# A change to a kernel

A Trainium2 kernel in raw Bass for eight cores. Each change is traced through the code before it is run; then its result is given, and at the end why.

## The inputs

The reference program's inputs, by name, type and shape, before any split over the cores:

~~~text
x: float32 [16, 56, 56, 384]
L0_conv_w_h: float32 [384, 384]
L0_conv_b_h: float32 [384]
L0_conv_w_c: float32 [384, 384]
L0_conv_b_c: float32 [384]
L0_conv_w_r1: float32 [384, 96]
L0_conv_b_r1: float32 [96]
L0_conv_w_r2: float32 [96, 1152]
L0_conv_b_r2: float32 [1152]
L0_conv_w_p: float32 [384, 384]
L0_conv_b_p: float32 [384]
~~~

## The kernel

This version passes the check below. Parts that the changes do not touch are left out, as marked.

~~~python
import numpy as np
import concourse.bass as bass
from concourse import mybir
from contextlib import ExitStack
WINDOW_W, WINDOW_C = 5, 20
LOW, HIGH = WINDOW_C // 2, WINDOW_C - WINDOW_C // 2 - 1
SHIFT_PERIOD = 8
SHIFTS = (-2, -1, 0, 1, 2, 1, 0, -1)
MOVED = tuple(r for r in range(SHIFT_PERIOD) if SHIFTS[r])
STILL = tuple(r for r in range(SHIFT_PERIOD) if not SHIFTS[r])
GROUPS = 32
EPS = 1e-5
TINY = 2.0 ** -63
P = 128
CORES = 8
ERF_TOP = (-2.72614225801306e-10, 2.77068142495902e-08, -2.10102402082508e-06, -5.69250639462346e-05,
           -7.34990630326855e-04, -2.95459980854025e-03, -1.60960333262415e-02)
ERF_LOW = (0.0, 0.0, -1.45660718464996e-05, -2.13374055278905e-04, -1.68282697438203e-03,
           -7.37332916720468e-03, -1.42647390514189e-02)
def geometry(shape):
    B, H, W, C = shape
    g = dict(B=B, H=H, W=W, C=C, KT=C // P, NPX=H * W, ROWS=8)
    g["PITCH"] = W + 2
    g["CHUNKS"] = H // g["ROWS"]
    g["CPX"] = g["ROWS"] * W
    return g
def edge_rows(C):
    KT, rows, at = C // P, [], 0
    for k in range(KT - 1):
        rows.append((k, P - LOW, LOW, at))
        at += LOW
    for k in range(1, KT):
        rows.append((k, 0, HIGH, at))
        at += HIGH
    return rows, at
def channel_slabs(C):
    KT, each = C // P, P // SHIFT_PERIOD
    def block(t, r):
        return [t * P + q * SHIFT_PERIOD + r for q in range(each)]
    last = [block(KT - 1, r) for r in MOVED]
    more = SHIFT_PERIOD - len(MOVED)
    slabs = [sum([block(t, r) for r in MOVED] + last[more * t:more * (t + 1)], []) for t in range(KT - 1)]
    rest = sum(last[more * (KT - 1):], [])
    return slabs, rest, [c for c in range(C) if c % SHIFT_PERIOD in STILL]
def constant_blob(g):
    C, KT, W, H = g["C"], g["KT"], g["W"], g["H"]
    blobs, at = ([], []), {}
    def put(name, a, blob=0):
        full = np.zeros((P, a.shape[1]), np.float32)
        full[:a.shape[0]] = a
        n = sum(b.shape[1] for b in blobs[blob])
        blobs[blob].append(full)
        at[name] = (n, n + a.shape[1])
# ... lines 54 to 61 left out
    slabs, rest, _ = channel_slabs(C)
# ... lines 63 to 70 left out
    rows, _ = edge_rows(C)
# ... lines 72 to 83 left out
    lost = np.stack([s <= -1, s <= -2, s >= 2, s >= 1], 1).astype(np.float64)
# ... lines 85 to 87 left out
    consts, ones = (np.concatenate(b, 1) for b in blobs)
    ones = np.ascontiguousarray(ones).view(np.uint16)[:, 1::2]
    return [np.ascontiguousarray(consts), np.ascontiguousarray(ones).view(np.float32)], at
class Steps:
    def __init__(self, eng, sem, per_image, image):
        self.eng, self.sem, self.per, self.base, self.k = eng, sem, per_image, per_image * image, 0
    def __call__(self, ins):
        self.k += 1
        ins.then_inc(self.sem, 1)
    def settle(self):
        self.eng.wait_ge(self.sem, self.base + self.k)
    def then(self, ins):
        self(ins)
        self.settle()
    def end(self):
        assert self.k == self.per, (self.k, self.per)
def build(nc, g, at, xT, whT, whsT, wcT, w_p, w_r1, w_r2, b_h, b_c, b_p, b_r1, b_r2, blob, ones, outT):
    f32, f16, bf16 = mybir.dt.float32, mybir.dt.float16, mybir.dt.bfloat16
    ALU, ACT, AX = mybir.AluOpType, mybir.ActivationFunctionType, mybir.AxisListType
    B, H, W, C, KT, NPX = (g[k] for k in ("B", "H", "W", "C", "KT", "NPX"))
    ROWS, CHUNKS, CPX, PITCH = (g[k] for k in ("ROWS", "CHUNKS", "CPX", "PITCH"))
    assert B == 2
    CQ = w_r1.shape[1]
    BANK = 512
    HALO = 2 * W
    SLAB = ROWS * PITCH
    LEAD = WINDOW_W
    WS = 64.0
    GM = KT * CHUNKS
    NF = 2 * KT
    SLOT = (0, 1, 2, 0, 1, 2, 1)
    SLOTS = 3
    USES = [SLOT.count(s) for s in range(SLOTS)]
    slabs, rest, still = channel_slabs(C)
    FULL, REST = len(slabs), len(rest)
    REST_K = 3 * REST
    NH = FULL * P + REST_K
    EACH = P // SHIFT_PERIOD
    STILL_AT, STILL_STEP = STILL[0], STILL[1] - STILL[0]
    XG0, XG1, XH, XA = 14, 13, 14, 11
    READS = (6, 5, 4, 0, 1, 2, 3)
    STAGED = (4, 5, 6)
    AHEAD = 2
    EDGES, EDGE_N = edge_rows(C)
    LOWROW = P // 2
    EDGE_K = LOWROW + EDGE_N
# ... lines 134 to 136 left out
    with ctx:
        def sb(name, shape, dt=f32):
            return ctx.enter_context(nc.sbuf_tensor(name, shape, dt))
        def sem(name):
            return ctx.enter_context(nc.semaphore(name))
        cst = sb("cst", [P, blob.shape[1]])
        one16 = sb("one16", [P, 2 * ones.shape[1]], bf16)
# ... lines 144 to 146 left out
        wc = sb("wc", [P, KT, C])
        wcg = sb("wcg", [P, KT, C])
        r_h = sb("r_h", [P, KT, CQ])
        r_c = sb("r_c", [P, KT, CQ])
        cols = sb("cols", [P, 3, KT])
# ... lines 152 to 165 left out
        low = sb("low", [P, 2, 2, KT, SLAB], bf16)
# ... lines 167 to 170 left out
        first_x = [xin[:, c, :, :] for c in range(2)]
# ... lines 172 to 202 left out
        gA = sb("gA", [P, KT])
        gB = sb("gB", [P, KT])
        u = sb("u", [P, KT])
        u16 = sb("u16", [P, KT, 2], f16)
        u2 = sb("u2", [P, KT])
        bsum = sb("bsum", [P, KT])
        yb = sb("yb", [P, KT])
        lost = sb("lost", [P, KT])
        bias2 = sb("bias2", [P, KT])
        tinyc = sb("tinyc", [P, 1])
        ps_m = [ctx.enter_context(nc.psum_tensor(f"ps_m{s}", [P, BANK], f32)) for s in range(2)]
        ps_num = [ctx.enter_context(nc.psum_tensor(f"ps_num{s}", [P, BANK], f32)) for s in range(KT)]
        ps_den = [ctx.enter_context(nc.psum_tensor(f"ps_den{s}", [P, BANK], f32)) for s in range(2)]
        ps_p = ctx.enter_context(nc.psum_tensor("ps_p", [P, BANK], f32))
# ... lines 217 to 219 left out
        S_N, E_N = 2 * KT * SLAB, 2 * SLAB
        XG_N = 2 * KT * (LEAD + SLAB)
        second = [spare[:, 4 * S_N + e * XG_N:4 * S_N + (e + 1) * XG_N].bitcast(f32).rearrange("p (t n) -> p t n", t=KT)
                  for e in range(2)]
        def rows_buffer(done):
            return second if done >= CHUNKS and (done - CHUNKS) % 2 == 0 else (xg, xq)
        def rows_last(done):
            if done == CHUNKS:
                return 0
            return done if done < CHUNKS else done - 1
# ... lines 230 to 235 left out
        def buffer(done):
            return buffers[done % 2 if done < CHUNKS else (2, 3, 1, 0)[(done - CHUNKS) % 4]]
        def last_use(done):
            return max((d for d in range(done) if buffer(d)[0] is buffer(done)[0]), default=None)
        def lent(t, start, n, parts=P):
            return x1T[0:parts, t, start:start + n]
        def by_tile(a):
            return a.rearrange("p (t n) -> p t n", t=KT)
# ... lines 244 to 246 left out
        def k(name, parts=P):
            a, b = at[name]
            return cst[0:parts, a:b]
        def k16(name):
            a, b = at[name]
            return one16[:, a:b]
# ... lines 253 to 259 left out
        def rows_of(a, lead):
            return a[:, lead:lead + SLAB].rearrange("p (r w) -> p r w", w=PITCH)[:, :, 0:W]
        def all_rows(t):
            return t[:, :, LEAD:LEAD + SLAB].rearrange("p t (r w) -> p t r w", w=PITCH)[:, :, :, 0:W]
        def high(a):
            return a.bitcast(bf16).rearrange("p (n h) -> p n h", h=2)[:, :, 1]
        def windows(a):
            return a.rearrange("p (r w) -> p r w", w=PITCH)[:, :, WINDOW_W // 2:WINDOW_W // 2 + W]
        def shifted(eng, slot, times):
            eng.wait_ge(s_sh[slot], 16 * len(MOVES) * times)
            eng.wait_ge(s_shr[slot], 16 * len(REST_MOVES) * times)
        def folded(c):
            return (REST_K if c == FULL else P), (KT + c if c < KT else c - KT)
        def staged(img, d):
            return img > 0 and d in STAGED
        def x_chunk(img, d, part):
            if staged(img, d):
                return stg[:, STAGED.index(d), :, part, :]
            return hl[:, :, part, HALO + d * CPX:HALO + (d + 1) * CPX]
        def x_loaded(img, c):
            return xin[:, c % 2, :, :] if img else first_x[c]
        def x1_all(img, c):
            if img and c < AHEAD:
                return xin[:, c, :, :]
            a = (c - AHEAD if img else c) * CPX
            return x1T[:, :, a:a + CPX]
        def x1_chunk(img, kt, c):
            return x1_all(img, c)[:, kt, :]
        s_const = sem("const_loaded")
        s_w = sem("branch_weights_loaded")
        s_wc = sem("w_c_loaded")
        s_ws = sem("w_h_in_slab_order_loaded")
        s_w2 = sem("w_r2_loaded")
        s_wp = sem("w_p_loaded")
        s_bias = sem("biases_loaded")
        s_one = sem("zeros_and_ones_loaded")
        s_zero = sem("zeros_written")
        s_sR = sem("setup_products")
        s_rw = sem("mean_path_weights_written")
        s_sRc = sem("setup_products_copied")
        s_whi = sem("weights_high_written")
        s_wlo = sem("weights_low_written")
        s_x0 = [sem(f"first_x_loaded{c}") for c in range(CHUNKS)]
        s_x = [sem(f"x_loaded{s}") for s in range(2)]
        s_wsc = sem("weights_scaled")
        s_pl = sem("first_x_low_written")
        s_hi = sem("x_high_written")
        s_pf = sem("x_low_and_stats_written")
        s_sh = [sem(f"shifted_loaded{s}") for s in range(SLOTS)]
        s_shr = [sem(f"shifted_rest_loaded{s}") for s in range(SLOTS)]
        s_pad = sem("pads_written")
        s_c0 = sem("x_stat_steps")
# ... lines 312 to 364 left out
        s_out = sem("out_written")
        s_last = sem("last_out_stored")
        s_st = [sem(f"out_stored{b}") for b in range(2)]
        def wait(eng, s, value):
            if value > 0:
                eng.wait_ge(s, value)
        ROUND_READ = ("read:0 read:1 read:2 read:3 read:4 read:5 read:6 moments0 lost norm0 hidden gate bias",)
        ROUND_FOLD = ("fold:0 fold:1 fold:2 fold:3 fold:4 fold:5",)
        ROUND_FIRST = (
            "project:0.0 keep:0.0 read:0 project:0.1 keep:0.1 project:0.2 keep:0.2 read:1",
            "project:1.0 keep:1.0 read:2 project:1.1 keep:1.1 project:1.2 keep:1.2",
            "project:2.0 keep:2.0 read:3 project:2.1 keep:2.1 project:2.2 keep:2.2",
            "project:3.0 keep:3.0 read:4 project:3.1 keep:3.1 read:5 project:3.2 keep:3.2",
            "project:4.0 keep:4.0 read:6 project:4.1 keep:4.1 moments0 lost project:4.2 keep:4.2",
# ... lines 379 to 381 left out
        ROUND_BOTH = (
# ... lines 383 to 388 left out
        LEFT = CHUNKS - 1
        ROUND_LAST = (
# ... lines 391 to 395 left out
        BY_CHUNK = ("norm", "window", "energy", "edge", "tile")
        def items(words, i):
            for word in " ".join(words).split():
                word, _, img = word.partition("@")
                what, _, at_ = word.partition(":")
                c, _, n = at_.partition(".")
                c, n = int(c or 0), int(n or 0)
                if what not in BY_CHUNK or c < CHUNKS:
                    yield (what, c, n), int(img or i)
        def rounds(do):
            for words, i in ((ROUND_READ, -1), (ROUND_FOLD, 0), (ROUND_FIRST, 0), (ROUND_BOTH, 1), (ROUND_LAST, 2)):
                for it, img in items(words, i):
                    do(it, img)
        PARTED = [(wr2, wr16[:, 0, :], wr16[:, 1, :]), (wp_in, wp16[:, :, 0, :], wp16[:, :, 1, :])]
        EARLY = 2
        BY_ACT = 1
        BY_POOL = (0, 1, 2, 4, 5, 6)
        block = ctx.enter_context(nc.Block())
        def shift(eng, i, c, moves, ready):
            same = [d for d in range(CHUNKS) if SLOT[d] == SLOT[c]]
            prev = [d for d in same if d < c]
            if prev:
                eng.wait_ge(s_mm, GM * i + KT * (prev[-1] + 1))
            elif i:
                eng.wait_ge(s_mm, GM * (i - 1) + KT * (same[-1] + 1))
            for place, row, parts, tiles, src_parts in moves:
                a = HALO + c * CPX - SHIFTS[place] * W
                eng.dma_start(sh[row:row + EACH, SLOT[c], parts, 2:2 + CPX],
                              hl[place:P:SHIFT_PERIOD, tiles, src_parts, a:a + CPX]).then_inc(ready[SLOT[c]], 16)
        MOVES, REST_MOVES = [], []
        for j, place in enumerate(MOVED):
# ... lines 427 to 432 left out
                    REST_MOVES.append((place, copy * REST + more * EACH, 2 * FULL, FULL, part))
        def shifts(eng, what, c, n, i, moves, ready):
            if what == "moments0" and i < 0:
                eng.wait_ge(s_pf, CHUNKS)
                eng.wait_ge(s_pl, len(BY_POOL))
                shift(eng, 0, 1, moves, ready)
            elif what == "hidden":
                eng.wait_ge(s_pad, i + 2)
                shift(eng, i + 1, 0, moves, ready)
                if i < 0:
                    shift(eng, 0, 2, moves, ready)
            elif what == "shift":
                eng.wait_ge(s_pf, CHUNKS * (i + 2))
                shift(eng, i + 1, c, moves, ready)
            elif what == "staged":
                shift(eng, i, 1, moves, ready)
            elif what == "project" and n == KT - 1:
                for d in [d for d in range(c + 1, CHUNKS) if SLOT[d] == SLOT[c]][:1]:
                    if i:
                        eng.wait_ge(s_stc, 16 * len(STAGED))
                    shift(eng, i, d, moves, ready)
        @block.sync
        def _(sp):
            def load_x(c):
                sp.dma_start(first_x[c], x_v[0, READS[c]]).then_inc(s_x0[c], 16)
            def load_w(dst, src, ready):
                sp.dma_start(dst, src.rearrange("(t p) n -> p t n", p=P)).then_inc(ready, 16)
            for c in range(4):
                load_x(c)
            load_w(wh_in, whT, s_w)
            load_w(wr1, w_r1, s_w)
            for c in range(4, CHUNKS):
                load_x(c)
            sp.dma_start(cst[:, :], blob).then_inc(s_const, 16)
            sp.dma_start(one16[:, :].bitcast(f32), ones).then_inc(s_one, 16)
            load_w(wc[:, :, :], wcT, s_wc)
            for n, b in enumerate((b_h, b_c, b_p)):
                sp.dma_start(cols[:, n, :], b.rearrange("(t p) -> p t", p=P),
                             allow_slow_non_contiguous=True).then_inc(s_bias, 16)
            sp.dma_start(br1[:, :], b_r1.rearrange("(p o) -> p o", o=1),
                         allow_slow_non_contiguous=True).then_inc(s_bias, 16)
            sp.dma_start(wr2, w_r2).then_inc(s_w2, 16)
            sp.dma_start(br2[:, :, :], b_r2.rearrange("(t p s) -> p t s", p=P, s=3)).then_inc(s_bias, 16)
            load_w(wp_in, w_p, s_wp)
            load_w(wh[:, :, :], whsT, s_ws)
            def do(it, i):
                what, c, n = it
                if what == "read" and i >= 0 and c + 2 < CHUNKS:
                    img = i + 1
                    sp.wait_ge(s_pf, CHUNKS * img + c + 1)
                    sp.dma_start(xin[:, c % 2, :, :], x_v[img, READS[c + 2]]).then_inc(s_x[c % 2], 16)
                elif what == "fold" and i == 0 and c == NF - 1:
                    sp.wait_ge(s_f, NF)
                    for r in range(2):
                        sp.dma_start(xin[:, r, :, :], x_v[1, READS[r]]).then_inc(s_x[r], 16)
                elif what == "staged":
                    sp.wait_ge(s_mm, GM * i)
                    for m, d in enumerate(STAGED):
                        a = HALO + d * CPX
                        sp.dma_start(hl[:, :, :, a:a + CPX], stg[:, m, :, :, :]).then_inc(s_stc, 16)
                elif what == "energy":
                    done = CHUNKS * (i - 1) + c
                    if i == B:
                        sp.wait_ge(s_zero, 4 + 2 + 2)
                    wait(sp, s_el, done - 1)
                    sp.wait_ge(s_sq, done + 1)
                    sp.wait_ge(s_tap, done + 1)
                    for kt, first, count, row in EDGES:
                        sp.dma_start(buffer(done)[2][row:row + count, :, :],
                                     buffer(done)[0][first:first + count, :, kt, :]).then_inc(s_e[done % 2], 16)
                elif what == "tile" and CHUNKS * (i - 1) + c == CHUNKS * B - 1:
                    sp.wait_ge(s_out, KT * (CHUNKS * B - 1) + n + 1)
                    sp.dma_start(out_v[i - 1, c][:, n, :], x1_chunk(i - 1, n, c)).then_inc(s_last, 16)
                elif what == "tile" and n == KT - 1:
                    done = CHUNKS * (i - 1) + c
                    sp.wait_ge(s_out, KT * (done + 1))
                    sp.dma_start(out_v[i - 1, c], x1_all(i - 1, c)).then_inc(s_st[done % 2], 16)
                shifts(sp, what, c, n, i, MOVES, s_sh)
# ... lines 511 to 514 left out
        def rows_free(eng, done):
            wait(eng, s_q, rows_last(done))
            wait(eng, s_s, KT * rows_last(done))
            if done == CHUNKS:
                eng.wait_ge(s_zero, 4 + 2 + 2)
        def rows_ready(eng, done, kt):
            last = done - CHUNKS
            if done == 0:
                eng.wait_ge(s_xp, kt + 1)
            elif last < 0:
                eng.wait_ge(s_xg, KT * (done - 1) + kt + 1)
            elif kt < BY_ACT:
                eng.wait_ge(s_xg, KT * (CHUNKS - 1) + BY_ACT * last + kt + 1)
            else:
                eng.wait_ge(s_xp, KT + (KT - BY_ACT) * last + kt - BY_ACT + 1)
        def normalise(ops, i, c, tiles, ready):
            done = CHUNKS * (i - 1) + c
            for kt in tiles:
                ops.tensor_scalar(rows_of(rows_buffer(done)[0][:, kt], LEAD),
                                  x1_chunk(i - 1, kt, c).rearrange("p (r w) -> p r w", w=W),
                                  rs1[:, kt:kt + 1], nb1[:, kt:kt + 1], ALU.mult, ALU.add).then_inc(ready, 1)
        @block.gpsimd
        def _(pool):
# ... lines 538 to 541 left out
            def do(it, i):
                what, c, n = it
                if what == "energy" and i < B:
                    done = CHUNKS * (i - 1) + c
                    S = buffer(done)[0]
                    for q, final in ((0, s_sq), (1, s_tap)):
                        pool.wait_ge(final, done + 1)
                        flat = S[:, q, :, :].rearrange("p t n -> p (t n)")
                        nc.gpsimd.tensor_tensor(buffer(done)[1][:, q, :, :].rearrange("p t n -> p (t n)"), flat,
                                                high(flat), ALU.subtract).then_inc(s_lo, 1)
                elif what == "moments1" and i == B:
                    pool.wait_ge(s_mm, GM * B)
                    for free in [*second, *(ed for _, _, ed in buffers[2:])]:
                        nc.gpsimd.memset(free, 0.0).then_inc(s_zero, 1)
                elif what == "norm":
                    pool.wait_ge(s_c1, XG1 * i)
                    rows_free(pool, CHUNKS * (i - 1) + c)
                    normalise(nc.gpsimd, i, c, range(BY_ACT if i == B else 0, KT), s_xp)
                elif what == "tile" and i == B:
                    m = KT * (CHUNKS * (i - 1) + c) + n
                    pool.wait_ge(s_rat, m + 1)
                    pool.wait_ge(s_out, m)
                    x1 = x1_chunk(i - 1, n, c)
                    nc.gpsimd.tensor_tensor(x1, x1, rec[:, m % 2, :], ALU.add).then_inc(s_out, 1)
                elif what == "read" and i < 0:
                    if c in BY_POOL:
                        pool.wait_ge(s_hi, c + 1)
                        nc.gpsimd.tensor_tensor(x_chunk(0, READS[c], 1), first_x[c], x_chunk(0, READS[c], 0),
                                                ALU.subtract).then_inc(s_pl, 1)
                elif what == "norm0" and i < 0:
                    for n, (src, hi, lo) in enumerate(PARTED):
                        pool.wait_ge(s_wsc, n + 1)
                        pool.wait_ge(s_whi, n + 1)
                        nc.gpsimd.tensor_tensor(lo, src, hi, ALU.subtract).then_inc(s_wlo, 1)
                shifts(pool, what, c, n, i, REST_MOVES, s_shr)
            rounds(do)
        def rstd_start(act, s_v, s_l, s_r, var, lnv, rs, i):
            act.wait_ge(s_v, i + 1)
            nc.scalar.activation(lnv[:, :], var[:, :], ACT.Ln).then_inc(s_l, 1)
            act.wait_ge(s_l, i + 1)
            nc.scalar.activation(rs[:, :], lnv[:, :], ACT.Exp, scale=-0.5).then_inc(s_r, 1)
        @block.scalar
        def _(act):
            nc.scalar.preload_act_table_set("natural_log_exp_and_others")
            def part_high(n):
                src, hi, _ = PARTED[n]
                nc.scalar.activation(hi, src, ACT.Copy, scale=WS).then_inc(s_whi, 1)
            def part_scale(n):
                src, _, _ = PARTED[n]
                nc.scalar.activation(src, src, ACT.Copy, scale=WS).then_inc(s_wsc, 1)
            def branch(s, dst, f):
                act.wait_ge(s_sR, s + 1)
                nc.scalar.activation(dst[:, :, :], by_tile(ps_num[s][:, 0:KT * CQ]), ACT.Copy,
                                     scale=f).then_inc(s_rw, 1)
            def do(it, i):
                what, c, n = it
                if what == "norm0":
                    img = i + 1
                    rstd_start(act, s_v0, s_l0, s_r0, var0, lnv0, rs0, img)
                    if img == 0:
                        branch(1, r_c, 1.0)
                    act.wait_ge(s_padv, img + 1)
                    if img:
                        act.wait_ge(s_mm, GM * i + KT)
                        for s in range(SLOTS):
                            shifted(act, s, USES[s] * img)
                    for kt in range(KT):
# ... lines 609 to 611 left out
                    nc.scalar.copy(sh[:, 0, 0:2 * FULL, 1:2],
                                   padv[:, KT:KT + FULL, :].rearrange("p t k -> p (t k)").unsqueeze(2))
                    for a, b, part in ((0, 2 * REST, 0), (2 * REST, REST_K, 1)):
                        ins = nc.scalar.copy(sh[a:b, 0, 2 * FULL, 1:2], padv[a:b, KT + FULL, part:part + 1])
                    ins.then_inc(s_pad, 1)
                    if img == 0:
                        for n, loaded in enumerate((s_w2, s_wp)):
                            act.wait_ge(loaded, 16)
                            part_high(n)
                            part_scale(n)
                elif what == "norm1":
                    rstd_start(act, s_v1, s_l1, s_r1, var1, lnv1, rs1, i - 1)
                elif what == "gate":
                    act.wait_ge(s_am, i + 2)
                    nc.scalar.activation(al[:, :, :], al[:, :, :], ACT.Exp).then_inc(s_ae, 1)
                    act.wait_ge(s_g, i + 2)
                    act.wait_ge(s_pf, CHUNKS * (i + 2))
                    act.wait_ge(s_ws, 16)
                    act.wait_ge(s_wc, 16)
                    for kt in range(KT):
                        nc.scalar.activation(gated_h[:, kt, 0, :], wh[:, kt, 0:NH], ACT.Copy,
                                             scale=gA[:, kt:kt + 1]).then_inc(s_gh, 1)
                    for kt in range(KT):
                        nc.scalar.activation(wcg[:, kt, :], wc[:, kt, :], ACT.Copy,
                                             scale=gB[:, kt:kt + 1]).then_inc(s_gc, 1)
                    for kt in range(KT):
                        act.wait_ge(s_gz, KT * (i + 1) + kt + 1)
                        nc.scalar.copy(gated_c[:, kt, 0, :], wcg[:, kt, :]).then_inc(s_gh, 1)
                elif what == "fold":
# ... lines 641 to 645 left out
                    nc.scalar.activation(w16[0:n, i, c, 0, :], fold_ps[c % len(fold_ps)][0:n, 0:C], ACT.Copy,
                                         scale=rsw[0:n, q:q + 1]).then_inc(s_fh, 1)
                elif what == "read":
                    img, d = i + 1, READS[c]
                    if img:
                        act.wait_ge(s_x[c % 2], 16 * (c // 2 + 1))
                    else:
                        act.wait_ge(s_x0[c], 16)
                    if img and c == 0:
                        act.wait_ge(s_pl, len(BY_POOL))
                        act.wait_ge(s_pf, CHUNKS)
                    if img and not staged(img, d):
                        act.wait_ge(s_mm, GM * i + KT * (d + 1))
                        for e in ((0, 1) if d == 0 else (d + 1,)):
                            nth = sum(1 for f in range(e) if SLOT[f] == SLOT[e])
                            shifted(act, SLOT[e], (USES[SLOT[e]] * i + nth + 1))
                    nc.scalar.copy(x_chunk(img, d, 0), x_loaded(img, c)).then_inc(s_hi, 1)
                    if i < 0 and c == CHUNKS - 1:
                        branch(0, r_h, 2.0)
                elif what == "keep":
                    m = KT * c + n
                    act.wait_ge(s_mm, GM * i + m + 1)
                    if c == 0:
                        act.wait_ge(s_yb, KT * i + n + 1)
                    if n == 0 and i and c >= AHEAD:
                        act.wait_ge(s_st[(c - AHEAD) % 2], 16 * ((c - AHEAD) // 2 + 1))
                    a = 1 if c == 0 else 0
                    nc.scalar.activation(x1_chunk(i, n, c), ps_m[m % 2][:, a:a + CPX], ACT.Identity, bias=yb[:, n:n + 1],
                                         scale=1.0 / WS).then_inc(s_me, 1)
                elif what == "norm" and i == B:
                    act.wait_ge(s_c1, XG1 * B)
                    done = CHUNKS * (i - 1) + c
                    rows_free(act, done)
                    for kt in range(BY_ACT):
                        nc.scalar.activation(rows_of(rows_buffer(done)[0][:, kt], LEAD),
                                             x1_chunk(i - 1, kt, c).rearrange("p (r w) -> p r w", w=W), ACT.Identity,
                                             bias=nb1[:, kt:kt + 1], scale=rs1[:, kt:kt + 1]).then_inc(s_xg, 1)
                elif what == "window":
                    done = CHUNKS * (i - 1) + c
# ... lines 685 to 689 left out
                elif what == "energy":
                    done = CHUNKS * (i - 1) + c
                    act.wait_ge(s_s, KT * (done + 1))
                    S = buffer(done)[0][:, 0, :, :]
# ... lines 694 to 705 left out
        def newton(step, var, rs, tmp):
            step.then(nc.vector.tensor_tensor(tmp[:, :], rs[:, :], rs[:, :], ALU.mult))
            step.then(nc.vector.scalar_tensor_tensor(tmp[:, :], var[:, :], -0.5, tmp[:, :], ALU.mult, ALU.mult))
            step.then(nc.vector.scalar_tensor_tensor(rs[:, :], tmp[:, :], 1.5, rs[:, :], ALU.add, ALU.mult))
        @block.vector
        def _(dve):
            chains = {}
            def bias_sum():
                dve.wait_ge(s_bias, 16 * 5)
                nc.vector.tensor_scalar(bias2[:, :], cols[:, 0, :], 2.0, None, ALU.mult).then_inc(s_sRc, 1)
                dve.wait_ge(s_sRc, 1)
                nc.vector.tensor_tensor(bias2[:, :], bias2[:, :], cols[:, 1, :], ALU.add).then_inc(s_sRc, 1)
            def setup():
                dve.wait_ge(s_sR, 3)
                nc.vector.tensor_tensor(hconst[:, :], hc_ps, br1[:, :], ALU.add).then_inc(s_sRc, 1)
                dve.wait_ge(s_sRc, 3)
            def in_parts(step, mp):
                halves = high(mp[:, :, :, :].rearrange("p t k s -> p (t k s)")).rearrange(
                    "p (t k s) -> p t k s", k=3, s=2)
                step.then(nc.vector.tensor_tensor(mp[:, :, 1, :], mp[:, :, 0, :], halves[:, :, 0, :], ALU.subtract))
                return nc.vector.tensor_tensor(mp[:, :, 2, :], mp[:, :, 1, :], halves[:, :, 1, :], ALU.subtract)
            def joined(step, gs, ps):
                step.then(nc.vector.tensor_reduce(gs[:, :, :], ps.rearrange("p m (k s) -> p m s k", s=2), AX.X,
                                                  ALU.add))
                step.then(nc.vector.tensor_scalar(gs[:, :, :], gs[:, :, :], GROUPS / C, None, ALU.mult))
            def moments(step, st, mp, tmp):
                for kt in range(KT):
                    ins = nc.vector.bn_aggr(mp[:, kt, 0, :], st[:, kt, :, :].rearrange("p c s -> p (c s)"))
                step.then(ins)
                step.then(nc.vector.tensor_tensor(tmp[:, 0:KT], mp[:, :, 0, 0], mp[:, :, 0, 0], ALU.mult))
                step.then(nc.vector.tensor_tensor(mp[:, :, 0, 1], mp[:, :, 0, 1], tmp[:, 0:KT], ALU.add))
            def do(it, i):
                what, c, n = it
                if what == "read":
# ... lines 740 to 742 left out
                    for kt in range(KT):
                        ins = nc.vector.bn_stats(st0[:, kt, d, :], src[:, kt, :])
                    if d in (0, CHUNKS - 1):
                        e, a = (0, 0) if d == 0 else (2, CPX - 2 * W)
                        ins = nc.vector.tensor_reduce(rows[:, :, e:e + 2], src[:, :, a:a + 2 * W].rearrange(
                            "p t (r w) -> p t r w", w=W), AX.X, ALU.add)
                    if img or c not in BY_POOL:
                        dve.wait_ge(s_hi, m + 1)
                        ins = nc.vector.tensor_tensor(x_chunk(img, d, 1), src, x_chunk(img, d, 0), ALU.subtract)
                    ins.then_inc(s_pf, 1)
                elif what == "lost":
                    img = i + 1
                    step = chains["x"]
                    dve.wait_ge(s_const, 16)
                    dve.wait_ge(s_pf, CHUNKS * img + max(READS.index(0), READS.index(CHUNKS - 1)) + 1)
                    step.then(nc.vector.tensor_tensor(
                        rows[:, :, :], rows[:, :, :], k("lost").unsqueeze(1).to_broadcast([P, KT, 4]), ALU.mult))
# ... lines 760 to 797 left out
                elif what == "hidden":
# ... lines 799 to 817 left out
                    step.then(nc.vector.scalar_tensor_tensor(gel[:, :], hp[:, 4:5], 1.0, hp[:, 0:1], ALU.add, ALU.mult))
                    nc.vector.tensor_tensor(gel16[:, 1:2], gel[:, :], gel16[:, 0:1], ALU.subtract).then_inc(s_gel, 1)
                    step.end()
                elif what == "gate":
# ... lines 822 to 827 left out
                    nc.vector.tensor_tensor(al[:, :, :], al[:, :, :], mx[:, :].unsqueeze(2).to_broadcast([P, KT, 3]),
                                            ALU.subtract).then_inc(s_am, 1)
                    dve.wait_ge(s_ae, i + 2)
                    step(nc.vector.tensor_reduce(sm[:, :], al[:, :, :], AX.X, ALU.add))
                    step.then(nc.vector.tensor_tensor(gA[:, :], al[:, :, 0], al[:, :, 1], ALU.add))
                    step.then(nc.vector.reciprocal(sm[:, :], sm[:, :]))
                    nc.vector.scalar_tensor_tensor(gA[:, :], gA[:, :], WS, sm[:, :], ALU.mult, ALU.mult)
                    nc.vector.scalar_tensor_tensor(gB[:, :], al[:, :, 2], WS, sm[:, :], ALU.mult,
                                                   ALU.mult).then_inc(s_g, 1)
                    dve.wait_ge(s_g, i + 2)
                    step(nc.vector.tensor_tensor(u[:, :], gA[:, :], cols[:, 0, :], ALU.mult))
                    step.then(nc.vector.tensor_tensor(u2[:, :], gB[:, :], cols[:, 1, :], ALU.mult))
                    step.then(nc.vector.tensor_tensor(u[:, :], u[:, :], u2[:, :], ALU.add))
                    step.then(nc.vector.tensor_copy(u16[:, :, 0], u[:, :]))
                    step(nc.vector.tensor_tensor(u16[:, :, 1], u[:, :], u16[:, :, 0], ALU.subtract))
                    step.end()
                    for kt in range(KT):
                        dve.wait_ge(s_gh, NF * (i + 1) + kt + 1)
                        nc.vector.scalar_tensor_tensor(gated_h[:, kt, 1, :], wh[:, kt, 0:NH], gA[:, kt:kt + 1],
                                                       gated_h[:, kt, 0, :], ALU.mult, ALU.subtract).then_inc(s_gl, 1)
                    for kt in range(KT):
                        dve.wait_ge(s_gc, KT * (i + 1) + kt + 1)
                        z = wcg[:, kt, STILL_AT:C:STILL_STEP]
                        nc.vector.scalar_tensor_tensor(z, wh[:, kt, NH:NH + len(still)], gA[:, kt:kt + 1], z, ALU.mult,
                                                       ALU.add).then_inc(s_gz, 1)
                    for kt in range(KT):
                        dve.wait_ge(s_gh, NF * (i + 1) + KT + kt + 1)
                        nc.vector.tensor_tensor(gated_c[:, kt, 1, :], wcg[:, kt, :], gated_c[:, kt, 0, :],
                                                ALU.subtract).then_inc(s_gl, 1)
                elif what == "bias":
                    dve.wait_ge(s_b, i + 2)
                    wait(dve, s_yb, KT * (i + 1))
                    nc.vector.tensor_reduce(bsum[:, :], b_ps, AX.X, ALU.add).then_inc(s_bs, 1)
                    dve.wait_ge(s_bs, 2 * (i + 1) + 1)
                    nc.vector.scalar_tensor_tensor(bsum[:, :], bsum[:, :], 1.0 / (WS * WS), cols[:, 2, :], ALU.mult,
                                                   ALU.add).then_inc(s_bs, 1)
                    dve.wait_ge(s_bs, 2 * (i + 1) + 2)
                    nc.vector.tensor_tensor(bsum[:, :], bsum[:, :], gs0[:, 0:KT, 0], ALU.add).then_inc(s_br, 1)
                elif what == "fold":
# ... lines 867 to 876 left out
                    nc.vector.scalar_tensor_tensor(w16[a:b, i, c, part, :], m[a:b, 0:C], rsw[a:b, q:q + 1],
                                                   w16[a:b, i, c, 0, :], ALU.mult, ALU.subtract).then_inc(s_fl, 1)
                elif what == "keep":
                    m = KT * c + n
# ... lines 881 to 956 left out
        def _(pe):
            def group_moments(dst, mp, kinds):
                for q, (kind, m) in enumerate((kind, m) for kind in kinds for m in range(KT)):
                    near = [t for t in range(KT) if f"{kind}{t}{m}" in at]
                    for t in near:
                        last = nc.tensor.matmul(dst[:, q, :], k16(f"{kind}{t}{m}"),
                                                high(mp[:, t, :, :].rearrange("p k s -> p (k s)")),
                                                start=(t == near[0]), stop=(t == near[-1]))
                return last
            def branch(s, src):
                for n in range(KT):
                    for t in range(KT):
                        last = nc.tensor.matmul(ps_num[s][:, n * CQ:(n + 1) * CQ], src[:, t, n * P:(n + 1) * P],
                                                wr1[:, t, :], start=(t == 0), stop=(t == KT - 1))
                last.then_inc(s_sR, 1)
            def bank(done, n, q):
                return (ps_den[(KT * done + n) % 2] if q else ps_num[n])[:, 0:CPX]
            def own_channels(done, n, q):
                m = KT * done + n
                if q:
                    wait(pe, s_ln, m - 1)
                else:
                    wait(pe, s_rat, m - KT + 1)
                S, lo, _ = buffer(done)
                if done < CHUNKS:
                    nc.tensor.matmul(bank(done, n, q), k16("band"), windows(high(S[:, q, n, :])), start=True, stop=False)
                    nc.tensor.matmul(bank(done, n, q), k16("band"), windows(lo[:, q, n, :]), start=False, stop=False)
                else:
                    nc.tensor.matmul(bank(done, n, q), k("band32"), windows(S[:, q, n, :]), start=True, stop=False)
            def near_channels(done, n, q):
                edges = buffer(done)[2]
                nc.tensor.matmul(bank(done, n, q), k16(f"edge{n}")[0:EDGE_K, :], windows(high(edges[0:EDGE_K, q, :])),
                                 start=False, stop=True).then_inc(s_den if q else s_num, 1)
            pe.wait_ge(s_w, 16 * 2)
            branch(0, wh_in)
            def do(it, i):
                what, c, n = it
                if what == "norm0":
                    pe.wait_ge(s_one, 16)
                    pe.wait_ge(s_m0, i + 2)
                    group_moments(stat_ps, mp0, ("group", "slab")).then_inc(s_g0, 1)
                    if i < 0:
                        pe.wait_ge(s_wc, 16)
                        branch(1, wc)
                        pe.wait_ge(s_sRc, 2)
                        for t in range(KT):
                            last = nc.tensor.matmul(hc_ps, wr1[:, t, :], bias2[:, t:t + 1], start=(t == 0),
                                                    stop=(t == KT - 1))
                        last.then_inc(s_sR, 1)
                elif what == "norm1":
                    pe.wait_ge(s_m1, i)
                    group_moments(stat1_ps, mp1, ("group",)).then_inc(s_g1, 1)
                elif what == "hidden":
                    pe.wait_ge(s_hx, i + 2)
                    pe.wait_ge(s_rw, 2)
                    for s, r in enumerate((r_h, r_c)):
                        for t in range(KT):
# ... lines 1014 to 1016 left out
                elif what == "gate":
                    pe.wait_ge(s_gel, i + 2)
                    pe.wait_ge(s_wlo, 1)
                    for m in range(KT):
                        w = wr16[:, :, m * 3 * P:(m + 1) * 3 * P].rearrange("p k (c s) -> p k c s", s=3)
# ... lines 1022 to 1091 left out
def kernel(x, L0_conv_w_h, L0_conv_b_h, L0_conv_w_c, L0_conv_b_c, L0_conv_w_r1, L0_conv_b_r1, L0_conv_w_r2,
# ... lines 1093 to 1096 left out
    B, H, W, C = x.shape
    per = B // CORES
    g = geometry((per, H, W, C))
    (blob, ones), at = constant_blob(g)
    xT = np.ascontiguousarray(x.reshape(B, H * W, C).transpose(0, 2, 1))
    slabs, rest, still = channel_slabs(C)
# ... lines 1103 to 1110 left out
    args = {name: nc.dram_tensor(f"in_{name}", a.shape, mybir.dt.from_np(a.dtype), kind="ExternalInput").ap()
            for name, a in cores[0].items()}
    args["outT"] = nc.dram_tensor("out_xT", (per, C, H * W), mybir.dt.float32, kind="ExternalOutput").ap()
# ... lines 1114 to 1119 left out
~~~

## The check

Each version is built for the chip and then run in the instruction-level simulator with its race detector on. The run must end, and the outputs must be finite and agree with the reference within bounds. A version can fail by a data race, a semaphore race, a deadlock, NaN or inf, wrong values, a read of memory that it has not written, or a refusal by the build. The simulator fills memory that was never written with NaN and refuses most reads of bytes that still belong to an earlier tile.

## Change 1, to the kernel above

~~~diff
--- before.py
+++ after.py
@@ -301,8 +301,8 @@
         s_wlo = sem("weights_low_written")
         s_x0 = [sem(f"first_x_loaded{c}") for c in range(CHUNKS)]
         s_x = [sem(f"x_loaded{s}") for s in range(2)]
-        s_wsc = sem("weights_scaled")
-        s_pl = sem("first_x_low_written")
+        s_pl = sem("first_x_low_written_by_pool")
+        s_dl = sem("last_x_low_written")
         s_hi = sem("x_high_written")
         s_pf = sem("x_low_and_stats_written")
         s_sh = [sem(f"shifted_loaded{s}") for s in range(SLOTS)]
@@ -368,8 +368,8 @@
         def wait(eng, s, value):
             if value > 0:
                 eng.wait_ge(s, value)
-        ROUND_READ = ("read:0 read:1 read:2 read:3 read:4 read:5 read:6 moments0 lost norm0 hidden gate bias",)
-        ROUND_FOLD = ("fold:0 fold:1 fold:2 fold:3 fold:4 fold:5",)
+        ROUND_READ = ("read:0 read:1 read:2 read:3 read:4 read:5 read:6 moments0 lost norm0 part:0 hidden part:1 gate",)
+        ROUND_FOLD = ("fold:0 low bias@-1 fold:1 fold:2 fold:3 fold:4 fold:5",)
         ROUND_FIRST = (
             "project:0.0 keep:0.0 read:0 project:0.1 keep:0.1 project:0.2 keep:0.2 read:1",
             "project:1.0 keep:1.0 read:2 project:1.1 keep:1.1 project:1.2 keep:1.2",
@@ -409,7 +409,8 @@
         PARTED = [(wr2, wr16[:, 0, :], wr16[:, 1, :]), (wp_in, wp16[:, :, 0, :], wp16[:, :, 1, :])]
         EARLY = 2
         BY_ACT = 1
-        BY_POOL = (0, 1, 2, 4, 5, 6)
+        BY_POOL = (0, 1, 3, 5)
+        LATER = CHUNKS - 1
         block = ctx.enter_context(nc.Block())
         def shift(eng, i, c, moves, ready):
             same = [d for d in range(CHUNKS) if SLOT[d] == SLOT[c]]
@@ -436,11 +437,12 @@
                 eng.wait_ge(s_pf, CHUNKS)
                 eng.wait_ge(s_pl, len(BY_POOL))
                 shift(eng, 0, 1, moves, ready)
+            elif what == "low":
+                eng.wait_ge(s_dl, 1)
+                shift(eng, 0, 2, moves, ready)
             elif what == "hidden":
                 eng.wait_ge(s_pad, i + 2)
                 shift(eng, i + 1, 0, moves, ready)
-                if i < 0:
-                    shift(eng, 0, 2, moves, ready)
             elif what == "shift":
                 eng.wait_ge(s_pf, CHUNKS * (i + 2))
                 shift(eng, i + 1, c, moves, ready)
@@ -457,15 +459,13 @@
                 sp.dma_start(first_x[c], x_v[0, READS[c]]).then_inc(s_x0[c], 16)
             def load_w(dst, src, ready):
                 sp.dma_start(dst, src.rearrange("(t p) n -> p t n", p=P)).then_inc(ready, 16)
-            for c in range(4):
+            for c in range(CHUNKS):
                 load_x(c)
             load_w(wh_in, whT, s_w)
             load_w(wr1, w_r1, s_w)
-            for c in range(4, CHUNKS):
-                load_x(c)
+            load_w(wc[:, :, :], wcT, s_wc)
+            sp.dma_start(one16[:, :].bitcast(f32), ones).then_inc(s_one, 16)
             sp.dma_start(cst[:, :], blob).then_inc(s_const, 16)
-            sp.dma_start(one16[:, :].bitcast(f32), ones).then_inc(s_one, 16)
-            load_w(wc[:, :, :], wcT, s_wc)
             for n, b in enumerate((b_h, b_c, b_p)):
                 sp.dma_start(cols[:, n, :], b.rearrange("(t p) -> p t", p=P),
                              allow_slow_non_contiguous=True).then_inc(s_bias, 16)
@@ -568,11 +568,6 @@
                         pool.wait_ge(s_hi, c + 1)
                         nc.gpsimd.tensor_tensor(x_chunk(0, READS[c], 1), first_x[c], x_chunk(0, READS[c], 0),
                                                 ALU.subtract).then_inc(s_pl, 1)
-                elif what == "norm0" and i < 0:
-                    for n, (src, hi, lo) in enumerate(PARTED):
-                        pool.wait_ge(s_wsc, n + 1)
-                        pool.wait_ge(s_whi, n + 1)
-                        nc.gpsimd.tensor_tensor(lo, src, hi, ALU.subtract).then_inc(s_wlo, 1)
                 shifts(pool, what, c, n, i, REST_MOVES, s_shr)
             rounds(do)
         def rstd_start(act, s_v, s_l, s_r, var, lnv, rs, i):
@@ -586,9 +581,6 @@
             def part_high(n):
                 src, hi, _ = PARTED[n]
                 nc.scalar.activation(hi, src, ACT.Copy, scale=WS).then_inc(s_whi, 1)
-            def part_scale(n):
-                src, _, _ = PARTED[n]
-                nc.scalar.activation(src, src, ACT.Copy, scale=WS).then_inc(s_wsc, 1)
             def branch(s, dst, f):
                 act.wait_ge(s_sR, s + 1)
                 nc.scalar.activation(dst[:, :, :], by_tile(ps_num[s][:, 0:KT * CQ]), ACT.Copy,
@@ -599,7 +591,8 @@
                     img = i + 1
                     rstd_start(act, s_v0, s_l0, s_r0, var0, lnv0, rs0, img)
                     if img == 0:
-                        branch(1, r_c, 1.0)
+                        act.wait_ge(s_w2, 16)
+                        part_high(0)
                     act.wait_ge(s_padv, img + 1)
                     if img:
                         act.wait_ge(s_mm, GM * i + KT)
@@ -615,10 +608,8 @@
                         ins = nc.scalar.copy(sh[a:b, 0, 2 * FULL, 1:2], padv[a:b, KT + FULL, part:part + 1])
                     ins.then_inc(s_pad, 1)
                     if img == 0:
-                        for n, loaded in enumerate((s_w2, s_wp)):
-                            act.wait_ge(loaded, 16)
-                            part_high(n)
-                            part_scale(n)
+                        act.wait_ge(s_wp, 16)
+                        part_high(1)
                 elif what == "norm1":
                     rstd_start(act, s_v1, s_l1, s_r1, var1, lnv1, rs1, i - 1)
                 elif what == "gate":
@@ -626,6 +617,7 @@
                     nc.scalar.activation(al[:, :, :], al[:, :, :], ACT.Exp).then_inc(s_ae, 1)
                     act.wait_ge(s_g, i + 2)
                     act.wait_ge(s_pf, CHUNKS * (i + 2))
+                    act.wait_ge(s_pl, len(BY_POOL))
                     act.wait_ge(s_ws, 16)
                     act.wait_ge(s_wc, 16)
                     for kt in range(KT):
@@ -653,6 +645,7 @@
                         act.wait_ge(s_x0[c], 16)
                     if img and c == 0:
                         act.wait_ge(s_pl, len(BY_POOL))
+                        act.wait_ge(s_dl, 1)
                         act.wait_ge(s_pf, CHUNKS)
                     if img and not staged(img, d):
                         act.wait_ge(s_mm, GM * i + KT * (d + 1))
@@ -662,6 +655,7 @@
                     nc.scalar.copy(x_chunk(img, d, 0), x_loaded(img, c)).then_inc(s_hi, 1)
                     if i < 0 and c == CHUNKS - 1:
                         branch(0, r_h, 2.0)
+                        branch(1, r_c, 1.0)
                 elif what == "keep":
                     m = KT * c + n
                     act.wait_ge(s_mm, GM * i + m + 1)
@@ -746,10 +740,19 @@
                         e, a = (0, 0) if d == 0 else (2, CPX - 2 * W)
                         ins = nc.vector.tensor_reduce(rows[:, :, e:e + 2], src[:, :, a:a + 2 * W].rearrange(
                             "p t (r w) -> p t r w", w=W), AX.X, ALU.add)
-                    if img or c not in BY_POOL:
+                    if img or c not in (*BY_POOL, LATER):
                         dve.wait_ge(s_hi, m + 1)
                         ins = nc.vector.tensor_tensor(x_chunk(img, d, 1), src, x_chunk(img, d, 0), ALU.subtract)
                     ins.then_inc(s_pf, 1)
+                elif what == "low":
+                    d = READS[LATER]
+                    dve.wait_ge(s_hi, CHUNKS)
+                    nc.vector.tensor_tensor(x_chunk(0, d, 1), first_x[LATER], x_chunk(0, d, 0),
+                                            ALU.subtract).then_inc(s_dl, 1)
+                elif what == "part":
+                    src, hi, lo = PARTED[c]
+                    dve.wait_ge(s_whi, c + 1)
+                    nc.vector.scalar_tensor_tensor(lo, src, WS, hi, ALU.mult, ALU.subtract).then_inc(s_wlo, 1)
                 elif what == "lost":
                     img = i + 1
                     step = chains["x"]
@@ -835,12 +838,6 @@
                     nc.vector.scalar_tensor_tensor(gB[:, :], al[:, :, 2], WS, sm[:, :], ALU.mult,
                                                    ALU.mult).then_inc(s_g, 1)
                     dve.wait_ge(s_g, i + 2)
-                    step(nc.vector.tensor_tensor(u[:, :], gA[:, :], cols[:, 0, :], ALU.mult))
-                    step.then(nc.vector.tensor_tensor(u2[:, :], gB[:, :], cols[:, 1, :], ALU.mult))
-                    step.then(nc.vector.tensor_tensor(u[:, :], u[:, :], u2[:, :], ALU.add))
-                    step.then(nc.vector.tensor_copy(u16[:, :, 0], u[:, :]))
-                    step(nc.vector.tensor_tensor(u16[:, :, 1], u[:, :], u16[:, :, 0], ALU.subtract))
-                    step.end()
                     for kt in range(KT):
                         dve.wait_ge(s_gh, NF * (i + 1) + kt + 1)
                         nc.vector.scalar_tensor_tensor(gated_h[:, kt, 1, :], wh[:, kt, 0:NH], gA[:, kt:kt + 1],
@@ -854,6 +851,12 @@
                         dve.wait_ge(s_gh, NF * (i + 1) + KT + kt + 1)
                         nc.vector.tensor_tensor(gated_c[:, kt, 1, :], wcg[:, kt, :], gated_c[:, kt, 0, :],
                                                 ALU.subtract).then_inc(s_gl, 1)
+                    step(nc.vector.tensor_tensor(u[:, :], gA[:, :], cols[:, 0, :], ALU.mult))
+                    step.then(nc.vector.tensor_tensor(u2[:, :], gB[:, :], cols[:, 1, :], ALU.mult))
+                    step.then(nc.vector.tensor_tensor(u[:, :], u[:, :], u2[:, :], ALU.add))
+                    step.then(nc.vector.tensor_copy(u16[:, :, 0], u[:, :]))
+                    step(nc.vector.tensor_tensor(u16[:, :, 1], u[:, :], u16[:, :, 0], ALU.subtract))
+                    step.end()
                 elif what == "bias":
                     dve.wait_ge(s_b, i + 2)
                     wait(dve, s_yb, KT * (i + 1))
@@ -989,6 +992,8 @@
                                  start=False, stop=True).then_inc(s_den if q else s_num, 1)
             pe.wait_ge(s_w, 16 * 2)
             branch(0, wh_in)
+            pe.wait_ge(s_wc, 16)
+            branch(1, wc)
             def do(it, i):
                 what, c, n = it
                 if what == "norm0":
@@ -996,8 +1001,6 @@
                     pe.wait_ge(s_m0, i + 2)
                     group_moments(stat_ps, mp0, ("group", "slab")).then_inc(s_g0, 1)
                     if i < 0:
-                        pe.wait_ge(s_wc, 16)
-                        branch(1, wc)
                         pe.wait_ge(s_sRc, 2)
                         for t in range(KT):
                             last = nc.tensor.matmul(hc_ps, wr1[:, t, :], bias2[:, t:t + 1], start=(t == 0),
~~~

### Trace

1. Hunks in order.
- Semaphores: `s_wsc` goes, `s_dl` comes.
- Item strings: `part:0` and `part:1` enter the read round; `low` and `bias@-1` follow `fold:0`.
- `BY_POOL` becomes (0, 1, 3, 5) and `LATER` is 6.
- `shifts`: image 0's chunk 2 shift moves from `hidden` to `low`.
- SP: the order of the initial loads changes.
- Pool: the `norm0` subtraction into `wr16`/`wp16` goes.
- ACT: `part_scale` goes; `part_high` and `branch(1, ...)` move; waits on `s_pl` and `s_dl` are added.
- DVE: `low` and `part` are added; the `u`/`u16` steps move to the end of `gate`.
- PE: `branch(1, wc)` moves ahead of the rounds.

2. Do the item strings parse? `bias@-1` splits at "@" into `bias` and `-1`, and `int(img or i)` gives -1, so image 0's bias keeps its index. `low` has an empty number, so c=0, with i=0 from the round. `part:0` and `part:1` give c=0 and 1, which index the two entries of `PARTED`. `part`, `low` and `bias` are not in `BY_CHUNK` and are always yielded. In the shown code only DVE acts on `part`. DVE, SP and Pool act on `low`.

3. Low halves of image 0. `READS` is (6,5,4,0,1,2,3). Pool takes c=0,1,3,5, which are chunks 6,5,0,2. DVE takes c=2 and c=4 inside `read`, chunks 4 and 1. `low` takes c=6, chunk 3. All seven are written once. `s_pf` gains one per read, seven in total; at c=6 the incremented instruction is the `bn_stats`, since `LATER` skips the subtraction. `s_pl` reaches 4, matching `len(BY_POOL)`.

4. Does the chunk 1 shift at `moments0` read chunk 3? Its source starts at `HALO + CPX - SHIFTS*W`, with shifts up to 2 rows. It therefore covers the last rows of chunk 0, chunk 1 and the first rows of chunk 2. Their low halves come from Pool (c=3), DVE (c=4) and Pool (c=5). `s_pf` at 7 and `s_pl` at 4 cover all three. Pool's own wait on `s_hi` at 6 covers the high half of chunk 2. Chunk 3 is not touched.

5. The chunk 0 shift at `hidden` reads the top pad, chunk 0 and the start of chunk 1. The same queue has already waited for `s_pf` and `s_pl`, and now waits for `s_pad`. The chunk 2 shift reads chunks 1, 2 and 3; chunk 3's low half is the late one. Both queues run `eng.wait_ge(s_dl, 1)` first, and DVE waited for `s_hi` at `CHUNKS` before writing, so the high half is also ordered. `SLOT[2]` is 2, its first use, so `prev` is empty and no matmul wait is due.

6. PE reads chunk 3 unshifted at project 3. Which wait orders it after `low`? The PE lines for project are left out. Image 0's chunk 2 product needs slot 2, whose DMAs are issued only after `s_dl`. A PE wait on `s_sh[2]` before project 2 therefore carries `s_dl` into project 3. Chunks 0, 1, 2, 4, 5 and 6 are carried by the chunk 1 shift's waits. The exact wait lines are unseen, but these shifts have no other completion signal than `s_sh` and `s_shr`.

7. Is `first_x[6]` still intact when `low` reads it? It is now read after `gate` and `fold:0`. Candidate overwriters: `gated_h`/`gated_c`, `w16`, `stg`, `xin`, x1T. The allocations are left out. SP reloads `xin` only after `s_f` reaches `NF`, and ACT's gate waits for all of `s_pf`. That pattern fits gated weights living in `xin`, where only `first_x[0]` and `[1]` lie. Pool reads both of those, and the added `act.wait_ge(s_pl, len(BY_POOL))` orders the reads that the removed Pool work used to order through `s_wlo`. ACT's first image 1 read writes `stg` after `s_dl`. `keep:0` of image 0 waits for `s_yb`, which its own bias chain must precede, and DVE runs `low` before `bias`. Nothing printed overwrites `first_x[6]` earlier.

8. `part`. ACT writes hi as src times 64. DVE computes `src * WS - hi` after `s_whi` reaches c+1, so src has been loaded transitively through `s_w2` or `s_wp`. Since src is no longer scaled in place, the result equals the old one; multiplication by 64 is a power of two. The operands are SBUF tensors and an immediate, legal on DVE. Can it hang? `part_high(0)` precedes ACT's `s_padv` wait, and `part_high(1)` follows `s_pad`. DVE's `part:0` needs only the first. `part:1` comes after DVE's `norm0` and `hidden`, so even a late `s_padv` increment is behind it. The second hi needs no later DVE work.

9. Does PE `fold:0` read `wp16` before its low half exists, now that `bias` follows it? Fold needs the gated weights. DVE increments `s_gl` in `gate`, after `part:1` in its own queue. The Trainium skill says the VectorE queue is strict FIFO, and engine-attached increments fire on completion. A wait for `s_gl` therefore implies `s_wlo` at 2.

10. The `u` steps. The `Steps` calls in `gate` keep their number and relative order: reduce, gA sum, reciprocal, then the u group. `end()` still sees the same k. gA and gB are settled by `dve.wait_ge(s_g, i + 2)`. `u16` is read by PE's `bias`, later than `gate` on every queue. For image 1 PE's bias waits longer, yet ACT's gate needs only `s_g`, `s_gh` partners and `s_gz`, none produced by bias. No cycle.

11. `bias` after `fold:0`. PE: fold 0, bias, fold 1; DVE and ACT follow the same order. DVE's bias waits for `s_b`, which PE gives without needing fold 1. The bank of `b_ps` against `fold_ps` is left out. Before the change the folds followed bias directly, with PE writing fold banks while DVE could still be reading `b_ps`. Separate banks or an unseen wait are implied, and no printed line shows a clash.

12. `branch(1, wc)`. PE waits `s_w` at 32 and then `s_wc` at 16, and writes `ps_num[1]` while ACT may read `ps_num[0]`: different banks. `s_sR` counts 1, 2, then 3 after `hc_ps`. ACT's two branch calls wait for 1 and 2, so `s_rw` reaches 2 before `hidden`. ACT reaches them after its seven high copies, and PE's part depends on loads only. `hc_ps` still waits for `s_sRc` at 2.

13. SP loads. None has a wait, and each consumer waits on its own semaphore: `s_const` before `lost`, `s_one` before PE's moments, and shared `s_bias` and `s_w` only at full count. Order is therefore free. Semaphores number the same as before. The added waits for `s_pl` and `s_dl` on ACT depend on Pool reads and on DVE's `low`. DVE's `low` waits for `s_hi` at 7, all issued in the first round. Image 1's first `s_hi` increment is behind ACT's `s_dl` wait, so no cycle arises.

14. Weighing. The riskiest access is DVE's late read of `first_x[6]` and its write of chunk 3's low half. The write is closed for readers by `eng.wait_ge(s_dl, 1)`, and the `stg` reuse by ACT's own `s_dl` wait. What remains is unseen aliasing and the bank of `b_ps`. The forecast is that it passes.

Verdict before the run: it passes the check (chance of passing: 80 in 100).

### Result

The version passed the check. It also gave the right result on a Trainium2 chip.

## Why change 1 passed

A near version deadlocked:

~~~text
DeadlockException: Deadlock detected!
simulate(): machine quiescent with 45 timeline(s) still parked — deadlock:
  core 0 I-107: parked on SemWait { wait: SyncWait { sync_type: semaphore, id: 164, ant_name: Some("fold_product"), wait_mode: sem_ge_imm, wait_value: Some(6), wait_reg: None }, receive_overhead_ns: 0 }
  core 0 I-1400: parked on SemWait { wait: SyncWait { sync_type: semaphore, id: 162, ant_name: Some("bias_product"), wait_mode: sem_ge_imm, wait_value: Some(2), wait_reg: None }, receive_overhead_ns: 11 }
[cut]
~~~

From that version to this one:

~~~diff
--- before.py
+++ after.py
@@ -370,5 +370,5 @@
                 eng.wait_ge(s, value)
         ROUND_READ = ("read:0 read:1 read:2 read:3 read:4 read:5 read:6 moments0 lost norm0 part:0 hidden part:1 gate",)
-        ROUND_FOLD = ("fold:0 low bias fold:1 fold:2 fold:3 fold:4 fold:5",)
+        ROUND_FOLD = ("fold:0 low bias@-1 fold:1 fold:2 fold:3 fold:4 fold:5",)
         ROUND_FIRST = (
             "project:0.0 keep:0.0 read:0 project:0.1 keep:0.1 project:0.2 keep:0.2 read:1",
~~~

The easiest place to break was the image index of the moved `bias` item. `items` yields `int(img or i)`, and `rounds` gives `ROUND_FOLD` i = 0, while the old string `ROUND_READ` gave -1. The suffix in `bias@-1` restores -1. DVE then runs `dve.wait_ge(s_b, i + 2)` as a wait for 1, the count of image 0's bias product.

The near version wrote plain `bias`, so i was 0 and that wait asked for 2. I-1400, parked on `bias_product` at 2, is likely this wait. A second bias product belongs to image 1, whose bias item comes later in every engine's item list, and DVE cannot pass its own wait to do the earlier work. PE's bias lines are left out; with i = 0 its wait is likely one image ahead too. I-107, parked on `fold_product` at 6, is likely SP's `sp.wait_ge(s_f, NF)`: NF is 6, and `fold:1` to `fold:5` stand behind the bias item.

The rule comes from the code: where an item's index sets its wait values, moving it between rounds must keep that index.

The late low half holds separately. `eng.wait_ge(s_dl, 1)` precedes the chunk 2 shift, and ACT waits for `s_dl` before its image 1 reads.

The trace in hindsight. Step 2 decided it: `int(img or i)` gives -1 for `bias@-1`, so the bias waits keep image 0's counts. It did not work out the deadlock that plain `bias` would cause; the near run supplies that. Step 10 is false where it says that ACT's gate needs only `s_g`, `s_gh` partners and `s_gz`: the printed lines also wait for `s_am`, `s_pf`, `s_pl`, `s_ws` and `s_wc`. None of these is produced by `bias`, so its conclusion stands. Steps 6, 7 and 11 rested on left-out lines: PE's project waits, the aliases of `first_x`, and the bank of `b_ps` against `fold_ps`. The pass and the correct chip result show no failure from these, but do not reveal the lines. Step 8's account of `s_padv`, step 9's PE fold wait and step 10's reader of `u16` also used unprinted lines.

To carry over. When a work item moves between rounds that supply different image indices, recompute each of its wait values under the new index on every engine, and check that the increments they need come from the same item or from items placed earlier.
